# Attention kernel: start-up projection order and engine split, double-buffered block outputs with a later softmax division, and relocated layer-norm accumulators

A Trainium2 kernel in raw Bass for eight cores, reviewed for correctness before it was run.

## The reference

~~~python
import numpy as np
import jax
import jax.numpy as jnp
def _softmax(x, axis=-1):
    return jax.nn.softmax(x, axis=axis)
def _gelu(x):
    return jax.nn.gelu(x, approximate=True)
def _silu(x):
    return jax.nn.silu(x)
def _sigmoid(x):
    return jax.nn.sigmoid(x)
def _layernorm(x, axis=-1, eps=1e-5):
    m = jnp.mean(x, axis=axis, keepdims=True)
    v = jnp.var(x, axis=axis, keepdims=True)
    return (x - m) / jnp.sqrt(v + eps)
def _scatter_add(tgt, idx, src, axis=0):
    return tgt.at[idx].add(src)
def _segment_sum(src, seg, n):
    return jax.ops.segment_sum(src, seg, n)
kernel_name = 'mk_seq_preln_d1_jaxref_1024_35d2e1'
def setup_inputs(seed: int = 0):
    np.random.seed(seed)
    _w = jnp.asarray
    def _L0_attn_setup():
        import jax, jax.numpy as jnp
        import numpy as np
        EMBED = 1024
        N_HEAD = 16
        HEAD_DIM = EMBED // N_HEAD
        key = jax.random.key(seed)
        ks = jax.random.split(key, 9)
        def xavier(k, shape, fan_in, fan_out):
            bound = float(np.sqrt(6.0 / (fan_in + fan_out)))
            return jax.random.uniform(k, shape, jnp.float32, -bound, bound)
        x = jax.random.normal(ks[0], (4, 2048, EMBED), jnp.float32)
        wq = xavier(ks[1], (N_HEAD, EMBED, HEAD_DIM), EMBED, HEAD_DIM)
        wk = xavier(ks[2], (N_HEAD, EMBED, HEAD_DIM), EMBED, HEAD_DIM)
        wv = xavier(ks[3], (N_HEAD, EMBED, HEAD_DIM), EMBED, HEAD_DIM)
        bq = jnp.zeros((N_HEAD, 1, HEAD_DIM), jnp.float32)
        bk = jnp.zeros((N_HEAD, 1, HEAD_DIM), jnp.float32)
        bv = jnp.zeros((N_HEAD, 1, HEAD_DIM), jnp.float32)
        bnd = 1.0 / float(np.sqrt(EMBED))
        wo = jax.random.uniform(ks[4], (EMBED, EMBED), jnp.float32, -bnd, bnd)
        bo = jax.random.uniform(ks[5], (EMBED,), jnp.float32, -bnd, bnd)
        return {'x': x, 'wq': wq, 'bq': bq, 'wk': wk, 'bk': bk, 'wv': wv, 'bv': bv, 'wo': wo, 'bo': bo}
    _L0_attn_in = _L0_attn_setup()
    def _L0_ffn_setup():
        import jax, jax.numpy as jnp
        import numpy as np
        D_IN, D_HID = (1024, 4096)
        def _ternary(key, shape):
            return jax.random.randint(key, shape, -1, 2).astype(jnp.float32)
        def _tlin(x, w, s):
            return jnp.einsum('bsi,oi->bso', x, w) * s
        key = jax.random.key(seed)
        ks = jax.random.split(key, 12)
        inv = lambda fan: 1.0 / np.sqrt(fan).astype(np.float32)
        return {'x': jax.random.normal(ks[0], (4, 2048, D_IN), dtype=jnp.float32), 'w1_w': _ternary(ks[1], (D_HID, D_IN)), 'w1_s': jax.random.uniform(ks[2], (D_HID,), dtype=jnp.float32) * inv(D_IN), 'w2_w': _ternary(ks[3], (D_HID, D_IN)), 'w2_s': jax.random.uniform(ks[4], (D_HID,), dtype=jnp.float32) * inv(D_IN), 'h1_w': _ternary(ks[5], (D_HID, D_HID)), 'h1_s': jax.random.uniform(ks[6], (D_HID,), dtype=jnp.float32) * inv(D_HID), 'h2_w': _ternary(ks[7], (D_HID, D_HID)), 'h2_s': jax.random.uniform(ks[8], (D_HID,), dtype=jnp.float32) * inv(D_HID), 'w3_w': _ternary(ks[9], (D_IN, D_HID)), 'w3_s': jax.random.uniform(ks[10], (D_IN,), dtype=jnp.float32) * inv(D_HID)}
    _L0_ffn_in = _L0_ffn_setup()
    _d = {
        "L0_attn_x": _L0_attn_in["x"],
        "L0_attn_wq": _L0_attn_in["wq"],
        "L0_attn_bq": _L0_attn_in["bq"],
        "L0_attn_wk": _L0_attn_in["wk"],
        "L0_attn_bk": _L0_attn_in["bk"],
        "L0_attn_wv": _L0_attn_in["wv"],
        "L0_attn_bv": _L0_attn_in["bv"],
        "L0_attn_wo": _L0_attn_in["wo"],
        "L0_attn_bo": _L0_attn_in["bo"],
        "L0_ffn_w1_w": _L0_ffn_in["w1_w"],
        "L0_ffn_w1_s": _L0_ffn_in["w1_s"],
        "L0_ffn_w2_w": _L0_ffn_in["w2_w"],
        "L0_ffn_w2_s": _L0_ffn_in["w2_s"],
        "L0_ffn_h1_w": _L0_ffn_in["h1_w"],
        "L0_ffn_h1_s": _L0_ffn_in["h1_s"],
        "L0_ffn_h2_w": _L0_ffn_in["h2_w"],
        "L0_ffn_h2_s": _L0_ffn_in["h2_s"],
        "L0_ffn_w3_w": _L0_ffn_in["w3_w"],
        "L0_ffn_w3_s": _L0_ffn_in["w3_s"],
    }
    _x0 = _d["L0_attn_x"]
    _d["L0_attn_x"] = jax.random.normal(jax.random.fold_in(jax.random.key(seed), 1), (8, 2048, 1024), dtype=_x0.dtype)
    del _x0
    return _d
def reference(L0_attn_x, L0_attn_wq, L0_attn_bq, L0_attn_wk, L0_attn_bk, L0_attn_wv, L0_attn_bv, L0_attn_wo, L0_attn_bo, L0_ffn_w1_w, L0_ffn_w1_s, L0_ffn_w2_w, L0_ffn_w2_s, L0_ffn_h1_w, L0_ffn_h1_s, L0_ffn_h2_w, L0_ffn_h2_s, L0_ffn_w3_w, L0_ffn_w3_s):
    def _L0_attn_ref(x, wq, bq, wk, bk, wv, bv, wo, bo):
        import jax, jax.numpy as jnp
        import numpy as np
        EMBED = 1024
        N_HEAD = 16
        HEAD_DIM = EMBED // N_HEAD
        q = jnp.einsum('bsd,hde->bhse', x, wq) + bq
        k = jnp.einsum('bsd,hde->bhse', x, wk) + bk
        v = jnp.einsum('bsd,hde->bhse', x, wv) + bv
        scale = 1.0 / jnp.sqrt(jnp.asarray(q.shape[-1], q.dtype))
        scores = jax.nn.softmax(jnp.einsum('bhse,bhte->bhst', q, k) * scale, axis=-1)
        att = jnp.einsum('bhst,bhte->bhse', scores, v)
        b, h, s, e = att.shape
        att = att.transpose(0, 2, 1, 3).reshape(b, s, h * e)
        return att @ wo.T + bo
    def _L0_ffn_ref(x, w1_w, w1_s, w2_w, w2_s, h1_w, h1_s, h2_w, h2_s, w3_w, w3_s):
        import jax, jax.numpy as jnp
        import numpy as np
        D_IN, D_HID = (1024, 4096)
        def _ternary(key, shape):
            return jax.random.randint(key, shape, -1, 2).astype(jnp.float32)
        def _tlin(x, w, s):
            return jnp.einsum('bsi,oi->bso', x, w) * s
        h = jax.nn.silu(_tlin(x, w1_w, w1_s)) * _tlin(x, w2_w, w2_s)
        h = jax.nn.gelu(_tlin(h, h1_w, h1_s), approximate=False)
        h = jax.nn.gelu(_tlin(h, h2_w, h2_s), approximate=False)
        return _tlin(h, w3_w, w3_s)
    x = L0_attn_x
    x = x + _L0_attn_ref(_layernorm(x, axis=-1), L0_attn_wq, L0_attn_bq, L0_attn_wk, L0_attn_bk, L0_attn_wv, L0_attn_bv, L0_attn_wo, L0_attn_bo)
    x = x + _L0_ffn_ref(_layernorm(x, axis=-1), L0_ffn_w1_w, L0_ffn_w1_s, L0_ffn_w2_w, L0_ffn_w2_s, L0_ffn_h1_w, L0_ffn_h1_s, L0_ffn_h2_w, L0_ffn_h2_s, L0_ffn_w3_w, L0_ffn_w3_s)
    return x
~~~

## The kernel before

This version passed the check below.

Parts that the change does not touch are left out, as marked.

~~~python
import numpy as np
from contextlib import ExitStack
import concourse.bass as bass
import concourse.mybir as mybir
from concourse.bass_utils import run_bass_kernel_spmd
F32 = mybir.dt.float32
BF16 = mybir.dt.bfloat16
AF = mybir.ActivationFunctionType
ALU = mybir.AluOpType
AX = mybir.AxisListType
B, S, D, H, E, HID = 8, 2048, 1024, 16, 64, 4096
KD = D // 128
KH = HID // 128
NPAIR = H // 2
TC = S // 128
QS = float(8.0 ** -0.5)
LN_EPS = 1e-5
THALF = S // 2
ARENA_SIZE = 211968
def build_nc():
    nc = bass.Bass("TRN2", target_bir_lowering=False)
    xst = nc.dram_tensor("xst", [128, KD * S], F32, kind="ExternalInput").ap()
    xtm_d = nc.dram_tensor("xtm", [TC, 128, D], F32, kind="ExternalInput").ap()
    wq_d = nc.dram_tensor("wq", [128, 8192], F32, kind="ExternalInput").ap()
    wk_d = nc.dram_tensor("wk", [128, 8192], F32, kind="ExternalInput").ap()
    wv_d = nc.dram_tensor("wv", [128, 8192], F32, kind="ExternalInput").ap()
    wo_d = nc.dram_tensor("wo", [128, 8192], F32, kind="ExternalInput").ap()
    bq_d = nc.dram_tensor("bq", [128, 8], F32, kind="ExternalInput").ap()
    bk_d = nc.dram_tensor("bk", [128, 8], F32, kind="ExternalInput").ap()
    bv_d = nc.dram_tensor("bvr", [128, D], F32, kind="ExternalInput").ap()
    bo_d = nc.dram_tensor("bo", [128, 8], F32, kind="ExternalInput").ap()
    w1_d = nc.dram_tensor("w1", [KH, 128, KD * 128], F32, kind="ExternalInput").ap()
    w2_d = nc.dram_tensor("w2", [KH, 128, KD * 128], F32, kind="ExternalInput").ap()
    h1_d = nc.dram_tensor("h1", [KH, 128, KH * 128], F32, kind="ExternalInput").ap()
    h2_d = nc.dram_tensor("h2", [KH, 128, KH * 128], F32, kind="ExternalInput").ap()
    w3_d = nc.dram_tensor("w3", [KD, 128, KH * 128], F32, kind="ExternalInput").ap()
    s1_d = nc.dram_tensor("s1", [128, KH], F32, kind="ExternalInput").ap()
    s2_d = nc.dram_tensor("s2", [128, KH], F32, kind="ExternalInput").ap()
    sh1_d = nc.dram_tensor("sh1", [128, KH], F32, kind="ExternalInput").ap()
    sh2_d = nc.dram_tensor("sh2", [128, KH], F32, kind="ExternalInput").ap()
    s3_d = nc.dram_tensor("s3", [128, KD], F32, kind="ExternalInput").ap()
    out_fm = nc.dram_tensor("out_fm", [128, KD * S], F32, kind="ExternalOutput").ap()
    x2hbm = nc.dram_tensor("x2hbm", [128, KD * S], F32, kind="Internal").ap()
    xn1d = nc.dram_tensor("xn1d", [128, KD * THALF], BF16, kind="Internal").ap()
    dend = nc.dram_tensor("dend", [64, 512], F32, kind="Internal").ap()
    bsp = [nc.dram_tensor("bsp%d" % b, [2, 128, 15 * 512], BF16, kind="Internal").ap()
# ... lines 47 to 49 left out
    bo_sb = nc.alloc_sbuf_tensor("bo_sb", [128, 8], F32)[:]
    s1_sb = nc.alloc_sbuf_tensor("s1_sb", [128, KH], F32)[:]
    s2_sb = nc.alloc_sbuf_tensor("s2_sb", [128, KH], F32)[:]
    sh1_sb = nc.alloc_sbuf_tensor("sh1_sb", [128, KH], F32)[:]
    sh2_sb = nc.alloc_sbuf_tensor("sh2_sb", [128, KH], F32)[:]
    s3_sb = nc.alloc_sbuf_tensor("s3_sb", [128, KD], F32)[:]
    arena_base = (nc.sbuf_base + 31) & ~31
    assert arena_base + ARENA_SIZE <= nc.sbuf_top, (arena_base, nc.sbuf_top)
    def at(name, offset, cols, dtype):
        return nc.alloc_sbuf_tensor_at(name, [128, cols], dtype, offset=arena_base + offset)[:]
    q_sb = at("q_sb", 0, NPAIR * S, BF16)
    k_sb = at("k_sb", 32768, NPAIR * S, BF16)
    v_sb = at("v_sb", 65536, TC * NPAIR * 192, BF16)
    wv_sb = at("wv_sb", 114688, 8192, BF16)
    wo_sb = at("wo_sb", 114688, 8192, BF16)
    wqk = at("wqk", 131072, 4096, BF16)
    xres = at("xres", 131072, 2048, F32)
    xt = at("xt", 139264, 4096, BF16)
    pbuf = at("pbuf", 147456, 6144, BF16)
    bvrep_sb = at("bvrep", 159744, 1024, F32)
    q2buf = [at("q2a", 174080, 1024, BF16), at("q2b", 163840, 1024, BF16)]
    sE = at("sE", 167936, 512, F32)
    sO = at("sO", 169984, 512, F32)
    rb = at("rb", 172032, 512, F32)
    xnh = [at("xnh0", 179200, 8192, BF16), at("xnh1", 195584, 8192, BF16)]
    xring = [at("xr_0", 16384, 4096, F32), at("xr_1", 49152, 4096, F32)]
    x2a = [at("x2a0", 32768, 4096, F32), at("x2a1", 65536, 4096, F32)]
    x2b = [at("x2b%d" % x, o, 2048, F32) for x, o in enumerate((57344, 90112, 106496, 40960))]
    lnacc = [at("lnacc0", 159744, 2048, F32), at("lnacc1", 147456, 2048, F32)]
    lnm = [at("lnm0", 81920, 1024, F32), at("lnm1", 159744, 1024, F32)]
    lnv = [at("lnv0", 86016, 1024, F32), at("lnv1", 163840, 1024, F32)]
    lntmp2 = [x[:, 0:1024] for x in lnacc]
    lntmp = [x[:, 1024:2048] for x in lnacc]
    sqt = at("sqt", 155648, 1024, F32)
    ident = at("ident", 176128, 128, BF16)
    ones_bf = at("ones_bf", 176384, 128, BF16)
    ones_f = at("ones_f", 176640, 128, F32)
    bqs = at("bqs", 177152, 8, F32)
    bks = at("bks", 177184, 8, F32)
    cneg = at("cneg", 177216, 16, F32)
    nmx = at("nmx", 177280, 32, F32)
# ... lines 91 to 104 left out
    silu_t = [at("silu0", 167936, 1024, BF16), at("silu1", 169984, 1024, BF16)]
    btile = at("btile", 172032, 2 * 1024, BF16)
    MOFF = [s * 16384 for s in range(7)] + [179200, 195584]
    mats = [at("mat%d" % s, MOFF[s], 8192, BF16) for s in range(9)]
    x2r = [at("x2r%d" % s, MOFF[s], 2048, F32) for s in range(9)]
    ostg = [at("ostg%d" % s, MOFF[s] + 8192, 2048, F32) for s in range(9)]
    def xin(c):
        return xring[(c // 4) % 2][:, (c % 4) * 1024:(c % 4 + 1) * 1024]
    qk0 = [("k", 0), ("q", 0), ("k", 1), ("q", 1), ("k", 2), ("k", 3)]
    first_of = [(0, 1), (2, 3), (4,), (5,)]
    n = {"v": 0}
    es = ExitStack()
    with es:
        s_v = es.enter_context(nc.semaphore("s_v"))
        def vop(v, meth, *a, **kw):
            v.wait_ge(s_v, n["v"])
            getattr(v, meth)(*a, **kw).then_inc(s_v, 1)
            n["v"] += 1
            return n["v"]
        units = ([(j, h) for j in range(4) for h in range(2)]
                 + [(j, 0) for j in range(4, 8)] + [(j, 1) for j in range(4, 8)])
        blocks = [(j, 2 * h + b) for j, h in units for b in range(2)]
        NB = len(blocks)
        NS = NB * TC
        items = []
        for j in range(4):
            lead = [("q", j, 1), ("k", j + 1, 0), ("nq", j, 1), ("k", j + 1, 1), ("nk", j + 1, 0),
                    ("q", j + 1, 0), ("nk", j + 1, 1), ("v", 2 * j), ("nq", j + 1, 0), ("v", 2 * j + 1)]
            items += lead
        for j in range(5, 8):
            items += [("k", j, 0), ("k", j, 1), ("nk", j, 0), ("q", j, 0), ("nk", j, 1), ("nq", j, 0)]
        items += [("q", 4, 1), ("q", 5, 1), ("nq", 4, 1), ("q", 6, 1), ("nq", 5, 1),
                  ("q", 7, 1), ("nq", 6, 1), ("nq", 7, 1)]
        items += [("o", m) for m in range(KD)] + [("l", 0), ("l", 1)]
        idx_of = {it_: x for x, it_ in enumerate(items)}
        norms = [("nq", 0, 0), ("nk", 0, 0), ("nk", 0, 1)] + [x for x in items if x[0] in ("nq", "nk")]
        norm_no = {x: i for i, x in enumerate(norms)}
        pf_before = [sum(1 for y in items[:x] if y[0] != "o") for x in range(len(items) + 1)]
        o_not_before = 24 * TC + 19
        pace = 2.0
        side = [[] for _ in range(NS)]
        side_pre = [[] for _ in range(NS)]
        done = [[] for _ in range(NS)]
        done_at = {}
        free = 0
        last, credit = 0, 0
        for x, item in enumerate(items):
            s = free
            kind = item[0]
            if kind in ("nq", "nk"):
                s = max(s, done_at[(kind[1],) + item[1:]] + 3)
                side_pre[s].append((x, 0))
# ... lines 157 to 213 left out
        for nm in ("x0", "x1", "x2", "x3", "x4", "x5", "x6", "x7", "bqk", "bv", "cst", "id", "on",
# ... lines 215 to 220 left out
            sem[nm] = es.enter_context(nc.semaphore("a_" + nm))
        NP = 16
# ... lines 223 to 239 left out
        GH = 2 * NP + NP3
# ... lines 241 to 250 left out
        SN = {"S5": 0, "S2": 1, "S1": 2, "S6": 3, "S7": 4}
# ... lines 252 to 264 left out
        for nm in ("w1", "w2", "m5", "m2", "m3", "m4", "m1", "m6", "m7",
# ... lines 266 to 271 left out
            sem[nm] = es.enter_context(nc.semaphore("f_" + nm))
        with nc.psum_tensor("ps_f", [128, 4096], F32) as ps_f:
# ... lines 274 to 276 left out
            def half(c, which):
                o = (c % 2) * 2048 + which * 1024
                return ps_f[:, o:o + 1024]
            def pbank(b):
                return ps_f[:, b * 512:(b + 1) * 512]
            with nc.Block() as blk:
# ... lines 283 to 290 left out
                def _(g):
# ... lines 292 to 315 left out
                    for u, w, j in sorted(later, key=lambda y: y[0]):
                        if u:
                            g.wait_ge(sem["pd"], u)
                        else:
                            g.wait_ge(sem["qp"], 6)
                        if w == "o":
                            if j == 0:
                                g.wait_ge(sem["vp"], TC)
                            g.dma_start(wo_sb[:, j * 1024:(j + 1) * 1024],
                                        wo_d[:, j * 1024:(j + 1) * 1024]).then_inc(sem["wo"], 16)
# ... lines 326 to 331 left out
                def _(sy):
# ... lines 333 to 337 left out
                    load_x(1)
                    sy.dma_start(bqs, bq_d).then_inc(sem["bqk"], 16)
                    sy.dma_start(bks, bk_d).then_inc(sem["bqk"], 16)
                    for c in range(2, 8):
                        load_x(c)
                    sy.dma_start(bvrep_sb, bv_d).then_inc(sem["bv"], 16)
                    for c in range(8, TC):
                        load_x(c)
                    for dst, src in ((ones_f, ones_c), (bo_sb, bo_d), (s1_sb, s1_d), (s2_sb, s2_d),
                                     (sh1_sb, sh1_d), (sh2_sb, sh2_d), (s3_sb, s3_d)):
                        sy.dma_start(dst, src).then_inc(sem["cst"], 16)
                    def den_rows(I):
                        sy.wait_ge(sem["ev"], 2 * (I + 1))
                        if I >= 1:
                            sy.wait_ge(sem["rc"], I)
                        sy.dma_start(den[:, 0:4], sE[64:65, :]).then_inc(sem["da"], 16)
                        sy.dma_start(den[:, 4:8], sO[0:1, :]).then_inc(sem["da"], 16)
                    def den_rep(I):
                        sy.wait_ge(sem["rc"], I + 1)
                        sy.dma_start(dend[2 * I], rden[:, 0:4]).then_inc(sem["db"], 16)
                        sy.dma_start(dend[2 * I + 1], rden[:, 4:8]).then_inc(sem["db"], 16)
                        sy.wait_ge(sem["db"], 32 * (I + 1))
                        if I >= 1:
                            sy.wait_ge(sem["ml"], 2 * I)
                        sy.dma_start(rb[0:64, :], dend[2 * I:2 * I + 1].partition_broadcast(64)
                                     ).then_inc(sem["dc"], 16)
                        sy.dma_start(rb[64:128, :], dend[2 * I + 1:2 * I + 2].partition_broadcast(64)
                                     ).then_inc(sem["dc"], 16)
                    for it in range(NS):
                        I, c = it // TC, it % TC
                        if c == 2 and I >= 1:
                            den_rows(I - 1)
                        for x in done[it]:
                            if items[x][0] == "o":
                                m = items[x][1]
                                for b in range(2):
                                    sy.wait_ge(sem["x2e"], 2 * m + b + 1)
                                    sy.dma_start(x2hbm[:, m * S + b * 512: m * S + (b + 1) * 512],
                                                 x2p(b, m)).then_inc(sem["st0"], 16)
                        if c == 7 and I >= 1:
                            den_rep(I - 1)
                    den_rows(NB - 1)
                    den_rep(NB - 1)
                    for x in range(16):
                        b, m = 2 + x // 8, x % 8
                        sy.wait_ge(sem["x2e"], 16 + x + 1)
                        sy.dma_start(x2hbm[:, m * S + b * 512: m * S + (b + 1) * 512],
                                     x2p(b, m)).then_inc(sem["st1"], 16)
                @blk.tensor
                def _(t):
                    def transposes(c):
# ... lines 389 to 399 left out
                        ins.then_inc(sem["t"], 1)
                    def first_qk(x):
                        w, blk_ = qk0[x]
                        t.wait_ge(sem["te"], 4 * (blk_ + 1))
                        b, val = wbuf[(w, 0)]
                        t.wait_ge(sem["wb%d" % b], val)
                        if x >= 2:
                            t.wait_ge(sem["qe"], x - 1)
                        ins = None
                        for k in range(KD):
                            ins = t.matmul(pbank(4 + x % 2),
# ... lines 411 to 413 left out
                                           start=(k == 0), stop=(k == KD - 1))
                        ins.then_inc(sem["qp"], 1)
                    def v_chunk(c):
                        t.wait_ge(sem["te"], c + 1)
                        t.wait_ge(sem["wv0"], 16)
# ... lines 419 to 427 left out
                        ins.then_inc(sem["vp"], 1)
                    def first_norm(x):
                        t.wait_ge(sem["on"], 16)
                        t.wait_ge(sem["sq"], x + 1)
                        if x == 0:
                            t.wait_ge(sem["qe"], 6)
                        else:
                            t.wait_ge(sem["rd"], x)
                        ins = None
                        for b in range(2):
                            ins = t.matmul(pbank(4 + b), ones_bf,
                                           q2buf[x % 2][:, b * 512:(b + 1) * 512],
                                           start=True, stop=True)
                        ins.then_inc(sem["n"], 1)
                    for c in range(TC):
                        transposes(c)
                        if c >= 8:
                            v_chunk(c - 8)
                        if c % 4 == 3:
                            for x in first_of[c // 4]:
                                first_qk(x)
                    v_chunk(8)
                    first_norm(0)
                    v_chunk(9)
                    first_norm(1)
                    for c in range(10, 14):
                        v_chunk(c)
                    first_norm(2)
                    v_chunk(14)
                    v_chunk(15)
                    def scores(it):
                        I, c = it // TC, it % TC
                        j, qb = blocks[I]
                        if it == 0:
                            t.wait_ge(sem["qe"], 6)
                            t.wait_ge(sem["te"], TC)
                        elif it % 32 == 0:
                            need = [("q", j, qb // 2)] + ([("k", j, 1)] if j else [])
                            t.wait_ge(sem["pf"], max(pf_before[idx_of[y] + 1] for y in need))
# ... lines 467 to 477 left out
                    def values(a, second):
# ... lines 479 to 482 left out
                        if not second:
# ... lines 484 to 487 left out
                            elif c == 0:
                                t.wait_ge(sem["ev"], 2 * I)
                            if I == 0:
                                t.wait_ge(sem["vev"], c + 1)
# ... lines 492 to 506 left out
                    def banks_free(x):
                        if x == 0:
                            t.wait_ge(sem["vev"], TC)
                        elif items[x - 1][0] == "o":
                            t.wait_ge(sem["x2e"], 2 * items[x - 1][1] + 2)
# ... lines 512 to 531 left out
                    def side_round(x, r):
# ... lines 533 to 544 left out
                        if r == 0:
# ... lines 546 to 551 left out
                            elif kind == "o":
                                t.wait_ge(sem["wo"], 16 * KD)
                                t.wait_ge(sem["ml"], 2 * 24)
                            else:
                                t.wait_ge(sem["sq"], norm_no[item] + 1)
# ... lines 557 to 601 left out
                def _(sc):
# ... lines 603 to 609 left out
                    def normalize(c):
                        sc.wait_ge(sem["ap"], c // 2 + 1)
                        if c >= 4:
                            sc.wait_ge(sem["t"], c - 3)
                        sc.activation(xt[:, (c % 4) * 1024:(c % 4 + 1) * 1024], xin(c), AF.Identity,
                                      scale=rstd[:, c:c + 1], bias=nmr[:, c:c + 1]).then_inc(sem["xt"], 1)
                    def keep_t(c):
                        sc.wait_ge(sem["t"], c + 1)
                        sc.activation(
                            xnh[c // 8].rearrange("p (k s) -> p k s", s=1024)[:, :, (c % 8) * 128:(c % 8 + 1) * 128],
                            ps_f[:, (c % 2) * 1024:(c % 2 + 1) * 1024].rearrange("p (k s) -> p k s", s=128),
                            AF.Copy).then_inc(sem["te"], 1)
                    def keep_qk(x):
                        w, blk_ = qk0[x]
                        sc.wait_ge(sem["bqs"], 2)
                        sc.wait_ge(sem["qp"], x + 1)
                        sc.activation((q_sb if w == "q" else k_sb)[:, blk_ * 512:(blk_ + 1) * 512],
                                      pbank(4 + x % 2), AF.Identity, scale=QS,
                                      bias=(bqs if w == "q" else bks)[:, 0:1]).then_inc(sem["qe"], 1)
                    for b in range(10):
                        if b < 8:
                            rstd_rows(b)
                        if 1 <= b < 9:
                            normalize(2 * b - 2)
                            normalize(2 * b - 1)
                        if b >= 2:
                            keep_t(2 * b - 4)
                            keep_t(2 * b - 3)
                        if b >= 3 and b % 2 == 1:
                            for x in first_of[(b - 3) // 2]:
                                keep_qk(x)
                    for it in range(NS):
                        if it % 32 == 0:
                            sc.wait_ge(sem["cn"], it // 32 + 1)
                        sc.wait_ge(sem["scx"], it + 1)
                        if it >= 6:
                            sc.wait_ge(sem["att"], it - 5)
                        u = it // 32
                        sc.activation(pbuf[:, (it % 6) * 1024:(it % 6 + 1) * 1024],
                                      ps_f[:, (it % 2) * 1024:(it % 2 + 1) * 1024], AF.Exp,
                                      bias=cneg[:, u:u + 1]).then_inc(sem["exp"], 1)
                        if it == it_ln:
                            sc.wait_ge(sem["va"], 2)
                            sc.activation(lnv[0], lnv[0], AF.Ln).then_inc(sem["lnx"], 1)
                            sc.wait_ge(sem["lnx"], 1)
                            sc.activation(lnv[0], lnv[0], AF.Exp, scale=-0.5).then_inc(sem["rl"], 1)
                def ln_mean_var(v, h, b, p0, p1, done_sem):
                    mb = lnm[h][:, b * 512:(b + 1) * 512]
# ... lines 658 to 660 left out
                    v.wait_ge(s_v, n["v"])
                    v.scalar_tensor_tensor(vb, p1, 1.0 / D, vb, ALU.mult, ALU.subtract).then_inc(done_sem, 1)
                def ln_newton(v, h, ue, y):
                    vop(v, "tensor_mul", ue, ue, y)
# ... lines 665 to 674 left out
                def _(v):
# ... lines 676 to 689 left out
                    def newton(b):
# ... lines 691 to 701 left out
                        v.scalar_tensor_tensor(nmr[:, s2], mv[:, 4 * b:4 * b + 3:2], -1.0, rstd[:, s2],
                                               ALU.mult, ALU.mult).then_inc(sem["ap"], 1)
                    def keep_v(c):
                        v.wait_ge(sem["vp"], c + 1)
                        if c == 0:
                            v.wait_ge(sem["bv"], 16)
                        v.tensor_add(v_out(c, 0),
                                     pbank(6 + c % 2).rearrange("p (j t e) -> p j t e", t=2, e=64),
                                     bvrep_sb[:, 0:512].rearrange("p (j t e) -> p j t e", t=2, e=64)
                                     ).then_inc(sem["vev"], 1)
                    def squares(y):
                        x = norm_no[y]
                        kind, j, h = y
                        if x >= 5:
                            v.wait_ge(sem["pd"], idx_of[norms[x - 2]] + 1)
                        elif x >= 2:
                            v.wait_ge(sem["n"], x - 1)
                        src = (q_sb if kind == "nq" else k_sb)[:, j * S + h * 1024: j * S + (h + 1) * 1024]
                        v.tensor_mul(q2buf[x % 2], src, src).then_inc(sem["sq"], 1)
                    def guard(y):
                        kind, j, h = y
                        x = norm_no[y]
                        if kind == "nk" and h == 1:
                            v.tensor_max(kmx[:, j:j + 1], nmx[:, norm_no[("nk", j, 0)]:norm_no[("nk", j, 0)] + 1],
                                         nmx[:, x:x + 1]).then_inc(sem["km"], 1)
                        for hq in range(2):
                            xq, xk = norm_no[("nq", j, hq)], norm_no[("nk", j, 1)]
                            if max(xq, xk) == x:
                                u = units.index((j, hq))
                                v.wait_ge(sem["km"], j + 1)
                                v.tensor_scalar(cneg[:, u:u + 1], nmx[:, xq:xq + 1], kmx[:, j:j + 1], -0.505,
                                                ALU.add, ALU.mult).then_inc(sem["cn"], 1)
                    def first_max(x):
                        v.wait_ge(sem["n"], x + 1)
                        v.reduce_max(nmx[:, x:x + 1], ps_f[:, 2048:3072], axis=AX.X).then_inc(sem["rd"], 1)
                        v.wait_ge(sem["rd"], x + 1)
                        guard(norms[x])
                    for b in range(8):
                        stats(b)
                        if b == 0:
                            v.wait_ge(sem["bqk"], 32)
                            v.tensor_scalar_mul(bqs, bqs, QS).then_inc(sem["bqs"], 1)
                            v.tensor_scalar_mul(bks, bks, QS).then_inc(sem["bqs"], 1)
                        else:
                            newton(b - 1)
                        if b >= 6:
                            keep_v(2 * b - 12)
                            keep_v(2 * b - 11)
                    newton(7)
                    v.wait_ge(sem["qe"], 4)
                    squares(norms[0])
                    squares(("nk", 0, 0))
                    for c in range(4, 9):
                        keep_v(c)
                    first_max(0)
                    keep_v(9)
                    first_max(1)
                    v.wait_ge(sem["qe"], 6)
                    squares(("nk", 0, 1))
                    for c in range(10, 14):
                        keep_v(c)
                    first_max(2)
                    keep_v(14)
                    keep_v(15)
                    v.memset(vones[:, 64:128, 1, :], 1.0).then_inc(sem["vone"], 1)
                    def keep_block(I):
                        v.wait_ge(sem["att"], TC * (I + 1))
                        if I >= 1:
                            v.wait_ge(sem["ml"], 2 * I)
                        v.tensor_copy(sE, pbank(4)).then_inc(sem["ev"], 1)
                        v.tensor_copy(sO, pbank(5)).then_inc(sem["ev"], 1)
                    def recip(I):
                        v.wait_ge(sem["da"], 32 * (I + 1))
                        v.reciprocal(rden, den).then_inc(sem["rc"], 1)
                    def divide(I):
                        j, qb = blocks[I]
                        o = j * S + qb * 512
                        v.wait_ge(sem["dc"], 32 * (I + 1))
                        v.tensor_mul(q_sb[0:64, o:o + 512], sE[0:64, :], rb[0:64, :]).then_inc(sem["ml"], 1)
                        v.tensor_mul(q_sb[64:128, o:o + 512], sO[64:128, :], rb[64:128, :]).then_inc(sem["ml"], 1)
                    def finish(x):
                        item = items[x]
                        kind = item[0]
                        v.wait_ge(sem["pd"], x + 1)
                        if kind in ("q", "k"):
                            kind, j, h = item
                            dst, bias = (q_sb, bqs) if kind == "q" else (k_sb, bks)
                            ins = None
                            for u in range(2):
                                o = j * S + h * 1024 + u * 512
                                ins = v.tensor_scalar(dst[:, o:o + 512], pbank(6 + u), QS, bias[:, j:j + 1],
                                                      ALU.mult, ALU.add)
                            ins.then_inc(sem["pf"], 1)
# ... lines 795 to 836 left out
                            v.tensor_scalar_add(vb, vb, LN_EPS).then_inc(sem["va"], 1)
                        else:
                            v.reduce_max(nmx[:, norm_no[item]:norm_no[item] + 1], ps_f[:, 3072:4096], axis=AX.X
                                         ).then_inc(sem["pf"], 1)
                            v.wait_ge(sem["pf"], pf_before[x + 1])
                            guard(item)
                    v.wait_ge(sem["cst"], 16 * 7)
                    for it in range(NS):
                        I, c = it // TC, it % TC
                        if c == 1 and I >= 2:
                            divide(I - 2)
                        if c == 2 and I >= 1:
                            keep_block(I - 1)
                        for x in done[it]:
                            finish(x)
                        if c == 7 and I >= 1:
                            recip(I - 1)
                        if it == it_ln + 1:
                            v.wait_ge(sem["rl"], 1)
                            ln_newton(v, 0, lntmp2[0], lnv[0])
                        if it in ap_at:
                            m, b = ap_at[it]
                            ln_apply(v, 0, m, b, 2 * m + b, sem["xn0"])
                    for it in range(NS, max(ap_at) + 1):
                        m, b = ap_at[it]
                        ln_apply(v, 0, m, b, 2 * m + b, sem["xn0"])
                    divide(NB - 2)
                    keep_block(NB - 1)
                    def unit(x):
                        b, m = 2 + x // 8, x % 8
                        y = 16 + x
                        v.wait_ge(sem["wp"], x + 1)
                        v.wait_ge(sem["xr%d" % (y % 4)], 16 * (y // 4 + 1))
                        v.scalar_tensor_tensor(x2p(b, m), pbank((6, 7, 4, 5)[x % 4]), bo_sb[:, m:m + 1],
                                               xres[:, (y % 4) * 512:(y % 4 + 1) * 512], ALU.add, ALU.add
                                               ).then_inc(sem["x2e"], 1)
                    def unit_sums(x):
# ... lines 874 to 921 left out
                def _(t):
                    for x in range(16):
                        b, m = 2 + x // 8, x % 8
                        if x == 0:
                            t.wait_ge(sem["pf"], pf_before[len(items)])
                            t.wait_ge(sem["ml"], 2 * (NB - 1))
                        elif x == 2:
                            t.wait_ge(sem["ev"], 2 * NB)
                        elif x >= 4:
                            t.wait_ge(sem["x2e"], 16 + x - 3)
                        if x == 8:
                            t.wait_ge(sem["ml"], 2 * NB)
                        ins = None
                        for j in range(NPAIR):
# ... lines 936 to 944 left out
                def _(g):
# ... lines 946 to 976 left out
                    for hf in range(2):
# ... lines 978 to 986 left out
                        if hf == 0:
                            g.wait_ge(sem["t"], TC)
                        for q in range(4):
                            wtile(hf, hf * 4 * NP + q)
# ... lines 991 to 1156 left out
                def _(sc):
                    sc.wait_ge(sem["ml"], 2 * NB)
                    for lay, hf, mi, fr, nxt, gb in stages:
                        if lay == "w12":
                            for q in range(2 * NP):
                                c = hf * 2 * NP + q
                                m = worder[q]
                                if hf == 0 and q == 2:
                                    sc.wait_ge(sem["va1"], 2)
                                    sc.activation(lnv[1], lnv[1], AF.Ln).then_inc(sem["lnx"], 1)
                                    sc.wait_ge(sem["lnx"], 2)
                                    sc.activation(lnv[1], lnv[1], AF.Exp, scale=-0.5).then_inc(sem["rl1"], 1)
                                sc.wait_ge(sem["w1"], c + 1)
                                if c >= 2:
# ... lines 1171 to 1174 left out
                                sc.activation(silu_t[c % 2], half(c, 0), AF.Silu,
                                              scale=s1_sb[:, m:m + 1]).then_inc(sem["silu"], 1)
                            continue
                        for i in range(NP3 if lay == "w3" else NP):
# ... lines 1179 to 1200 left out
                            sc.activation(b12t, bank(g, "Y"), AF.Gelu,
                                          scale=ssb[:, i:i + 1]).then_inc(sem["b12"], 1)
                            sc.wait_ge(sem["m4"], g + 1)
                            sc.activation(b21t, bank(g, "Z"), AF.Gelu,
                                          scale=ssb[:, i + NP:i + NP + 1]).then_inc(sem["b21"], 1)
                            if lay == "h1" and i == 0:
                                if hf == 0:
# ... lines 1208 to 1212 left out
                            sc.activation(mats[nxt["B22"]][:, i * 512:(i + 1) * 512], c2buf, AF.Gelu,
                                          scale=ssb[:, i + NP:i + NP + 1]).then_inc(sem["b22"], 1)
                            sc.wait_ge(sem["c11"], g + 1)
                            sc.activation(mats[nxt["B11"]][:, i * 512:(i + 1) * 512], c1buf, AF.Gelu,
                                          scale=ssb[:, i:i + 1]).then_inc(sem["b11"], 1)
                @blk.vector
                def _(v):
# ... lines 1220 to 1243 left out
                    for lay, hf, mi, fr, nxt, gb in stages:
# ... lines 1245 to 1305 left out
                        for i in range(np_):
# ... lines 1307 to 1329 left out
                            if lay == "w3":
# ... lines 1331 to 1335 left out
                                v.scalar_tensor_tensor(
                                    ostg[xo][:, 512:1024], bank(g, "Y"), s3_sb[:, i:i + 1],
                                    x2r[xo][:, 512:1024], ALU.mult, ALU.add).then_inc(sem["b12"], 1)
                                v.wait_ge(sem["m4"], g + 1)
                                v.wait_ge(sem["xr21"], 16 * (no + 1))
                                if no >= 1:
                                    v.wait_ge(sem["o21"], 16 * no)
                                v.scalar_tensor_tensor(
                                    ostg[xo][:, 1024:1536], bank(g, "Z"),
                                    s3_sb[:, i + NP3:i + NP3 + 1],
                                    x2r[xo][:, 1024:1536], ALU.mult, ALU.add).then_inc(sem["b21"], 1)
                            else:
                                lb = bound(lay, hf)
# ... lines 1349 to 1363 left out
                            if lay == "w3":
# ... lines 1365 to 1368 left out
                                v.scalar_tensor_tensor(
                                    ostg[xo][:, 1536:2048], c2buf, s3_sb[:, i + NP3:i + NP3 + 1],
                                    x2r[xo][:, 1536:2048], ALU.mult, ALU.add).then_inc(sem["b22"], 1)
                            if lay != "w3" and i == NP - 1:
                                v.wait_ge(sem["ldB21"], 16 * (lb + 1))
# ... lines 1374 to 1381 left out
                            if lay == "w3":
# ... lines 1383 to 1386 left out
                                v.scalar_tensor_tensor(
                                    ostg[xo][:, 0:512], c1buf, s3_sb[:, i:i + 1],
                                    x2r[xo][:, 0:512], ALU.mult, ALU.add).then_inc(sem["b11"], 1)
                            if more:
                                sums_67(g + 1)
# ... lines 1392 to 1404 left out
def kernel(**inputs):
    ins = inputs
    x = np.asarray(ins["L0_attn_x"], np.float32)
    def stage_w(wmat):
        WT = np.ascontiguousarray(np.asarray(wmat, np.float32).T)
        kin, kout = WT.shape
        KC, MT = kin // 128, kout // 128
# ... lines 1412 to 1462 left out
~~~

## The change

The start-up phase interleaves the first Q/K projections and the V chunks with the transposes from one table, `start_order`. It moves the Q/K bias-and-scale evacuation from ScalarE to VectorE, so ScalarE only normalizes and keeps transposes. In the attention loop `sE` and `sO` become two-deep, so `keep_block` can free PSUM banks 4 and 5 without waiting for the previous division, and the reciprocal and division run later in each block. The first-half layer-norm accumulator moves into the `xnh1` area, which is no longer needed by then, to make room for the second pair of output buffers.

~~~diff
--- before.py
+++ after.py
@@ -67,16 +67,16 @@
     xt = at("xt", 139264, 4096, BF16)
     pbuf = at("pbuf", 147456, 6144, BF16)
     bvrep_sb = at("bvrep", 159744, 1024, F32)
     q2buf = [at("q2a", 174080, 1024, BF16), at("q2b", 163840, 1024, BF16)]
-    sE = at("sE", 167936, 512, F32)
-    sO = at("sO", 169984, 512, F32)
+    sE = [at("sE0", 167936, 512, F32), at("sE1", 159744, 512, F32)]
+    sO = [at("sO0", 169984, 512, F32), at("sO1", 165888, 512, F32)]
     rb = at("rb", 172032, 512, F32)
     xnh = [at("xnh0", 179200, 8192, BF16), at("xnh1", 195584, 8192, BF16)]
     xring = [at("xr_0", 16384, 4096, F32), at("xr_1", 49152, 4096, F32)]
     x2a = [at("x2a0", 32768, 4096, F32), at("x2a1", 65536, 4096, F32)]
     x2b = [at("x2b%d" % x, o, 2048, F32) for x, o in enumerate((57344, 90112, 106496, 40960))]
-    lnacc = [at("lnacc0", 159744, 2048, F32), at("lnacc1", 147456, 2048, F32)]
+    lnacc = [at("lnacc0", 195584, 2048, F32), at("lnacc1", 147456, 2048, F32)]
     lnm = [at("lnm0", 81920, 1024, F32), at("lnm1", 159744, 1024, F32)]
     lnv = [at("lnv0", 86016, 1024, F32), at("lnv1", 163840, 1024, F32)]
     lntmp2 = [x[:, 0:1024] for x in lnacc]
     lntmp = [x[:, 1024:2048] for x in lnacc]
@@ -110,9 +110,11 @@
     ostg = [at("ostg%d" % s, MOFF[s] + 8192, 2048, F32) for s in range(9)]
     def xin(c):
         return xring[(c // 4) % 2][:, (c % 4) * 1024:(c % 4 + 1) * 1024]
     qk0 = [("k", 0), ("q", 0), ("k", 1), ("q", 1), ("k", 2), ("k", 3)]
-    first_of = [(0, 1), (2, 3), (4,), (5,)]
+    start_order = {5: [("qk", 0)], 6: [("qk", 1)], 7: [("v", 0)], 8: [("v", 1)], 9: [("qk", 2)],
+                   10: [("qk", 3)], 11: [("v", 2)], 12: [("v", 3)], 13: [("qk", 4)],
+                   14: [("v", 4)], 15: [("v", 5)]}
     n = {"v": 0}
     es = ExitStack()
     with es:
         s_v = es.enter_context(nc.semaphore("s_v"))
@@ -139,9 +141,11 @@
         idx_of = {it_: x for x, it_ in enumerate(items)}
         norms = [("nq", 0, 0), ("nk", 0, 0), ("nk", 0, 1)] + [x for x in items if x[0] in ("nq", "nk")]
         norm_no = {x: i for i, x in enumerate(norms)}
         pf_before = [sum(1 for y in items[:x] if y[0] != "o") for x in range(len(items) + 1)]
-        o_not_before = 24 * TC + 19
+        o_not_before = 25 * TC + 10
+        def recip_at(I):
+            return 7 if I == NB - 1 else 10
         pace = 2.0
         side = [[] for _ in range(NS)]
         side_pre = [[] for _ in range(NS)]
         done = [[] for _ in range(NS)]
@@ -349,10 +353,10 @@
                     def den_rows(I):
                         sy.wait_ge(sem["ev"], 2 * (I + 1))
                         if I >= 1:
                             sy.wait_ge(sem["rc"], I)
-                        sy.dma_start(den[:, 0:4], sE[64:65, :]).then_inc(sem["da"], 16)
-                        sy.dma_start(den[:, 4:8], sO[0:1, :]).then_inc(sem["da"], 16)
+                        sy.dma_start(den[:, 0:4], sE[I % 2][64:65, :]).then_inc(sem["da"], 16)
+                        sy.dma_start(den[:, 4:8], sO[I % 2][0:1, :]).then_inc(sem["da"], 16)
                     def den_rep(I):
                         sy.wait_ge(sem["rc"], I + 1)
                         sy.dma_start(dend[2 * I], rden[:, 0:4]).then_inc(sem["db"], 16)
                         sy.dma_start(dend[2 * I + 1], rden[:, 4:8]).then_inc(sem["db"], 16)
@@ -373,9 +377,9 @@
                                 for b in range(2):
                                     sy.wait_ge(sem["x2e"], 2 * m + b + 1)
                                     sy.dma_start(x2hbm[:, m * S + b * 512: m * S + (b + 1) * 512],
                                                  x2p(b, m)).then_inc(sem["st0"], 16)
-                        if c == 7 and I >= 1:
+                        if c == recip_at(I) and I >= 1:
                             den_rep(I - 1)
                     den_rows(NB - 1)
                     den_rep(NB - 1)
                     for x in range(16):
@@ -440,22 +444,24 @@
                                            start=True, stop=True)
                         ins.then_inc(sem["n"], 1)
                     for c in range(TC):
                         transposes(c)
-                        if c >= 8:
-                            v_chunk(c - 8)
-                        if c % 4 == 3:
-                            for x in first_of[c // 4]:
+                        for kind, x in start_order.get(c, ()):
+                            if kind == "qk":
                                 first_qk(x)
+                            else:
+                                v_chunk(x)
+                    v_chunk(6)
+                    first_qk(5)
+                    v_chunk(7)
+                    first_norm(0)
                     v_chunk(8)
-                    first_norm(0)
-                    v_chunk(9)
                     first_norm(1)
-                    for c in range(10, 14):
+                    for c in range(9, 13):
                         v_chunk(c)
                     first_norm(2)
-                    v_chunk(14)
-                    v_chunk(15)
+                    for c in range(13, TC):
+                        v_chunk(c)
                     def scores(it):
                         I, c = it // TC, it % TC
                         j, qb = blocks[I]
                         if it == 0:
@@ -618,15 +624,8 @@
                         sc.activation(
                             xnh[c // 8].rearrange("p (k s) -> p k s", s=1024)[:, :, (c % 8) * 128:(c % 8 + 1) * 128],
                             ps_f[:, (c % 2) * 1024:(c % 2 + 1) * 1024].rearrange("p (k s) -> p k s", s=128),
                             AF.Copy).then_inc(sem["te"], 1)
-                    def keep_qk(x):
-                        w, blk_ = qk0[x]
-                        sc.wait_ge(sem["bqs"], 2)
-                        sc.wait_ge(sem["qp"], x + 1)
-                        sc.activation((q_sb if w == "q" else k_sb)[:, blk_ * 512:(blk_ + 1) * 512],
-                                      pbank(4 + x % 2), AF.Identity, scale=QS,
-                                      bias=(bqs if w == "q" else bks)[:, 0:1]).then_inc(sem["qe"], 1)
                     for b in range(10):
                         if b < 8:
                             rstd_rows(b)
                         if 1 <= b < 9:
@@ -634,11 +633,8 @@
                             normalize(2 * b - 1)
                         if b >= 2:
                             keep_t(2 * b - 4)
                             keep_t(2 * b - 3)
-                        if b >= 3 and b % 2 == 1:
-                            for x in first_of[(b - 3) // 2]:
-                                keep_qk(x)
                     for it in range(NS):
                         if it % 32 == 0:
                             sc.wait_ge(sem["cn"], it // 32 + 1)
                         sc.wait_ge(sem["scx"], it + 1)
@@ -708,8 +704,15 @@
                         v.tensor_add(v_out(c, 0),
                                      pbank(6 + c % 2).rearrange("p (j t e) -> p j t e", t=2, e=64),
                                      bvrep_sb[:, 0:512].rearrange("p (j t e) -> p j t e", t=2, e=64)
                                      ).then_inc(sem["vev"], 1)
+                    def keep_qk(x):
+                        w, blk_ = qk0[x]
+                        v.wait_ge(sem["bqs"], 2)
+                        v.wait_ge(sem["qp"], x + 1)
+                        v.tensor_scalar((q_sb if w == "q" else k_sb)[:, blk_ * 512:(blk_ + 1) * 512],
+                                        pbank(4 + x % 2), QS, (bqs if w == "q" else bks)[:, 0:1],
+                                        ALU.mult, ALU.add).then_inc(sem["qe"], 1)
                     def squares(y):
                         x = norm_no[y]
                         kind, j, h = y
                         if x >= 5:
@@ -743,43 +746,54 @@
                             v.tensor_scalar_mul(bqs, bqs, QS).then_inc(sem["bqs"], 1)
                             v.tensor_scalar_mul(bks, bks, QS).then_inc(sem["bqs"], 1)
                         else:
                             newton(b - 1)
-                        if b >= 6:
-                            keep_v(2 * b - 12)
-                            keep_v(2 * b - 11)
+                        for c in (2 * b - 5, 2 * b - 4):
+                            for kind, x in start_order.get(c, ()):
+                                if kind == "qk":
+                                    keep_qk(x)
+                                else:
+                                    keep_v(x)
                     newton(7)
-                    v.wait_ge(sem["qe"], 4)
-                    squares(norms[0])
-                    squares(("nk", 0, 0))
-                    for c in range(4, 9):
-                        keep_v(c)
+                    for c in range(11, TC):
+                        for kind, x in start_order[c]:
+                            if kind == "qk":
+                                keep_qk(x)
+                            else:
+                                keep_v(x)
+                        if c == 11:
+                            v.wait_ge(sem["qe"], 4)
+                            squares(norms[0])
+                            squares(("nk", 0, 0))
+                    keep_v(6)
+                    keep_qk(5)
+                    keep_v(7)
                     first_max(0)
-                    keep_v(9)
-                    first_max(1)
                     v.wait_ge(sem["qe"], 6)
                     squares(("nk", 0, 1))
-                    for c in range(10, 14):
+                    keep_v(8)
+                    first_max(1)
+                    for c in range(9, 13):
                         keep_v(c)
                     first_max(2)
-                    keep_v(14)
-                    keep_v(15)
+                    for c in range(13, TC):
+                        keep_v(c)
                     v.memset(vones[:, 64:128, 1, :], 1.0).then_inc(sem["vone"], 1)
                     def keep_block(I):
                         v.wait_ge(sem["att"], TC * (I + 1))
-                        if I >= 1:
-                            v.wait_ge(sem["ml"], 2 * I)
-                        v.tensor_copy(sE, pbank(4)).then_inc(sem["ev"], 1)
-                        v.tensor_copy(sO, pbank(5)).then_inc(sem["ev"], 1)
+                        if I >= 2:
+                            v.wait_ge(sem["ml"], 2 * (I - 1))
+                        v.tensor_copy(sE[I % 2], pbank(4)).then_inc(sem["ev"], 1)
+                        v.tensor_copy(sO[I % 2], pbank(5)).then_inc(sem["ev"], 1)
                     def recip(I):
                         v.wait_ge(sem["da"], 32 * (I + 1))
                         v.reciprocal(rden, den).then_inc(sem["rc"], 1)
                     def divide(I):
                         j, qb = blocks[I]
                         o = j * S + qb * 512
                         v.wait_ge(sem["dc"], 32 * (I + 1))
-                        v.tensor_mul(q_sb[0:64, o:o + 512], sE[0:64, :], rb[0:64, :]).then_inc(sem["ml"], 1)
-                        v.tensor_mul(q_sb[64:128, o:o + 512], sO[64:128, :], rb[64:128, :]).then_inc(sem["ml"], 1)
+                        v.tensor_mul(q_sb[0:64, o:o + 512], sE[I % 2][0:64, :], rb[0:64, :]).then_inc(sem["ml"], 1)
+                        v.tensor_mul(q_sb[64:128, o:o + 512], sO[I % 2][64:128, :], rb[64:128, :]).then_inc(sem["ml"], 1)
                     def finish(x):
                         item = items[x]
                         kind = item[0]
                         v.wait_ge(sem["pd"], x + 1)
@@ -842,16 +856,18 @@
                             guard(item)
                     v.wait_ge(sem["cst"], 16 * 7)
                     for it in range(NS):
                         I, c = it // TC, it % TC
-                        if c == 1 and I >= 2:
+                        if c == 8 and I >= 2:
                             divide(I - 2)
                         if c == 2 and I >= 1:
                             keep_block(I - 1)
                         for x in done[it]:
                             finish(x)
-                        if c == 7 and I >= 1:
+                        if c == recip_at(I) and I >= 1:
                             recip(I - 1)
+                        if I == NB - 1 and c == TC - 1:
+                            divide(I - 1)
                         if it == it_ln + 1:
                             v.wait_ge(sem["rl"], 1)
                             ln_newton(v, 0, lntmp2[0], lnv[0])
                         if it in ap_at:
@@ -859,9 +875,8 @@
                             ln_apply(v, 0, m, b, 2 * m + b, sem["xn0"])
                     for it in range(NS, max(ap_at) + 1):
                         m, b = ap_at[it]
                         ln_apply(v, 0, m, b, 2 * m + b, sem["xn0"])
-                    divide(NB - 2)
                     keep_block(NB - 1)
                     def unit(x):
                         b, m = 2 + x // 8, x % 8
                         y = 16 + x
~~~

## The check

The check is the build for the chip, then a run in the instruction-level simulator with its race detector on. The run must end, and the outputs must be finite and agree with the reference within bounds. The ways it can end:

A. it passes
B. a data race: two accesses to the same memory (SBUF, PSUM or DRAM) that nothing orders, a PSUM bank conflict among them
C. a semaphore race: a wait that different increments can meet, or an increment or clear that is not ordered with a wait and can change what the wait sees
D. deadlock or hang: instructions wait on each other for ever, whether the build finds the cycle, the simulator stops, or the run times out
E. NaN or inf turns up in an output or on the way
F. wrong values: finite, but they differ from the reference by more than the check allows
G. a read of memory that was never written or still holds another tile's data, or an access out of bounds
H. the build refuses the kernel: no space, an operand or instruction that the hardware rules do not allow, or a check of the builder such as low-precision accumulation
I. the chip stops the program with an error

## The review, before the run

**Memory overlaps (highest risk).**
- `sE1` covers 159744–161792, exactly columns 0:512 of `bvrep_sb`. `keep_v` reads only `bvrep_sb[:, 0:512]`, and all 16 calls precede `keep_block(1)` on VectorE. The eight side "v" items supply the other 512 columns, at 161792 and above.
- `sO1` covers 165888–167936, between the end of `q2b` (165888) and `sE0` (167936).
- `lnm1` and `lnv1` overlap `sE1` and `sO1`. Block 31 sits in index 1, so `divide(31)` must come first. TensorE waits `ml >= 2 * NB` at `x == 8`, and the half-1 statistics come after that wait, so it does.
- `lnacc0` now covers 195584–203776, inside `xnh1`. Its last projection reader is `("q", 7, 1)`. The "o" items follow, and `finish` waits `pd >= x + 1` before writing. `lntmp` and `lntmp2` move with it.
- The body of `ln_apply` is not shown. Called with half 0 it should write `xnh[0]`. If it wrote `xnh[1]`, `lntmp[0]` would be damaged. This is the place that deserves the least trust.

**sE/sO reuse.** `keep_block(I)` waits `ml >= 2 * (I - 1)`, so `divide(I-2)` has read that pair. The `den_rows(I-2)` DMA reads are also over, because `recip(I-2)` waited for the full `da`. In program order `divide(I-2)` runs at block I, c=8, and `keep_block(I)` at block I+1, c=2.

**Single buffers den, rden, rb.**
- `den_rows(I)` waits `rc >= I`.
- `recip(I)` waits on `da`, whose DMAs were issued after sync waited `db` for block I-1, so `rden` is free.
- `den_rep(I)` waits `ml >= 2 * I` before overwriting `rb`.
- No two blocks have increments in flight on `da`, `db` or `dc` together.

**Loop tail.** Divisions 0–29 run at c=8 of blocks 2–31, and `divide(30)` at it=511. Division 31 belongs to the unchanged tail. In block 31, `recip(30)` and `den_rep(30)` are at c=7. Sync then waits `ml >= 60`, met by `divide(29)` at c=8, which needs only `den_rep(29)` from block 30. There is no cycle. `divide(30)` finds `dc` at 992.

**"o" items.** TensorE waits `ml >= 48`. `divide(23)` is now at it=408, and `o_not_before` is 410. Eight items at about eight iterations each end near 474, so `it_ln` should stay well below 512. The hidden `ap_at` table must stay dense past `NS` if it reaches there.

**Start-up order.**
- VectorE evacuates qk0 and qk1 at b=5, v0 and v1 at b=6, and qk2 and qk3 at b=7.
- The tightest case is `keep_qk(3)`. It needs transpose 10, hence `normalize(10)` with `ap >= 6`. `newton(5)` at b=6 supplies that. It also needs `keep_t(8)`, in ScalarE round 6, which needs `stats(6)` and `newton(5)`.
- Chunks 12 and 13 need `newton(6)`, and 14 and 15 need `newton(7)`. Both precede their keeps.
- TensorE's tail is v6, qk5, v7, norm0, v8, norm1, v9–12, norm2, v13–15. VectorE's keeps and maxima follow the same order.
- `first_norm(0)` waits `qe >= 6`, met by `keep_qk(5)` before `first_max(0)`. `squares(("nk", 0, 1))` waits `n >= 1` and precedes `first_norm(2)`.

**PSUM.** Q/K alternates banks 4 and 5 with `qe >= x - 1`. The norms take both banks after all six evacuations. V uses banks 6 and 7 and transposes use 0–3.

**Same-engine reads.** The Trainium skill's VectorE page says program order alone does not make a read after a write safe. The code waits: `qe` before `squares`, `bqs` before `keep_qk`, and the `ev`–`da`–`dc` chain before `divide`.

**Numerics and operands.** `tensor_scalar(..., QS, bias, mult, add)` computes what the activation did, since `bqs` and `bks` are already scaled. `finish` already uses this form. Each `divide` multiply starts both SBUF inputs at the same partition, 0 or 64.

Chances: A 80, B 6, C 2, D 4, E 1, F 3, G 1, H 3, I 0.
Forecast: A

## The result

The version passed the check. It also gave the right result on a Trainium2 chip.

## Why

The version passed the check and gave the right result on a Trainium2 chip. No run with a part left out is shown, so each slip below is an inference from the code and was not run.

**The two-deep output buffers.** `keep_block(I)` writes `sE[I % 2]` and `sO[I % 2]` after `v.wait_ge(sem["ml"], 2 * (I - 1))`. That count means divisions 0 to I-2 are finished, and `divide(I-2)` is the last arithmetic reader of that pair. The denominator DMAs that read the same pair finished earlier, because `recip(I-2)` waited for the full `da` count. Indexing agrees at all three places: `keep_block`, `den_rows` and `divide` use `I % 2`.

The relaxed wait was required once the division moved. For a block I from 1 to 30, `keep_block(I)` stands at `c == 2` of block I+1 in VectorE's code, and `divide(I-1)` now stands later, at `c == 8`. With the old wait of `2 * I`, VectorE would have waited at `c == 2` for its own later instruction, which is a hang.

**The buffers that stayed single.**
- `den` is protected by `sy.wait_ge(sem["rc"], I)`.
- `rden` is protected by order on the sync queue: `den_rep(I-1)` waits for `db` before `den_rows(I)` issues the DMAs for which `recip(I)` waits.
- `rb` is protected by `sy.wait_ge(sem["ml"], 2 * I)`. For most blocks `divide(I-1)` also stands before `recip(I)` on VectorE, for which `den_rep(I)` waits. In block 31 `recip(30)` stands before `divide(29)`, so dropping the `ml` wait because `sE` is now doubled could have let block 30's reciprocals overwrite those of block 29.

**The last blocks.** In block 31, `recip(30)` is at `c == 7` and `divide(29)` at `c == 8`. `recip(30)` waits only for `da`, so VectorE reaches the division. It needs `dc` from `den_rep(29)`, issued in block 30. Sync's `den_rep(30)` then finds `ml` at 60, and `divide(30)` at iteration 511 finds `dc` at 992.

**Memory.** The second pair sits at 159744–161792 and 165888–167936. The old `lnacc0`, 8192 bytes from 159744, covered both. Adding the pair without moving `lnacc0` would have let the layer-norm sums and live attention outputs overwrite each other. At 195584 it lies in `xnh1`, whose last projection reader `("q", 7, 1)` precedes the "o" items in `items`. `finish` waits `pd >= x + 1` before it writes.

**The output projection inside the loop.** TensorE waits `ml >= 2 * 24` for an "o" item. `divide(23)` moved from iteration 401 to 408, and `o_not_before` moved from 403 to 410, so the projection still starts after the division's place.

**The start-up.** Evacuation of Q/K now shares VectorE's in-order stream with V. Both engines follow the same order: qk0, qk1, v0, v1, qk2, qk3, v2, v3, qk4, v4, v5, v6, qk5, v7. The delicate point is `first_norm(0)`, which waits `qe >= 6`. In VectorE's code `keep_qk(5)` stands before `first_max(0)`. Had `first_max(0)` come first, VectorE would have waited for `n`, TensorE for `qe`, and neither could move. When ScalarE did this evacuation, that order on VectorE did not matter.

**Not settled.** The inputs make `bq` and `bk` zero, so the check exercises the Q/K scale but would not notice a wrong bias column in the new `tensor_scalar`. The column, `[:, 0:1]`, is unchanged from the activation. The bodies of `ln_apply` and of the side "v" items are among the lines left out, so their safety rests on the pass. No timing is shown.

## On a chip

The simulator follows one timing of engines and DMAs, while the start-up and the block loop depend on waits that must hold under any timing. The chip run reported here gave the right result, so correctness is confirmed for that run; speed and other timings remain open. This rests on the result and on the waits in the code, not on a skill page.

## The review in hindsight

The forecast was right. The deciding step was to follow each resource through the moved division separately: `sE`/`sO` by parity, then `den`, `rden` and `rb`, which stayed single. Block 31 was worked with numbers: "Sync then waits `ml >= 60`, met by `divide(29)` at c=8".

The memory section was also right to start from byte ranges. It found that `sE1` covers exactly the half of `bvrep_sb` that `keep_v` reads, and that `keep_v` is finished by then.

Two small flaws can be named. "The tightest case is `keep_qk(3)`" singles out one among equals: `keep_qk(1)` in round 5 needs `newton(3)` from round 4, the same distance of one round. The numerics line did not notice that the Q/K biases are zero in the inputs, so the moved bias operand is hardly tested. Neither affects the forecast.

## What to carry to other kernels

When a buffer is doubled and its consumer moved later, recompute every wait that guarded the single buffer, and check separately the neighbours that stayed single. When work moves to another engine's in-order stream, write out both engines' sequences and confirm that no instruction waits for something behind it on its own engine. Compare the new byte ranges with every alias and find the last reader of each. Look also at which inputs are zero, because the check cannot vouch for those operands.
